# A change to a kernel

A Trainium2 kernel in raw Bass. Each change is traced through the code before it is run; then its result is given, and at the end why.

## The inputs

From the reference program:

~~~python
kernel_name = 'mk_lm_tower_d1_tok_ids768_r4_17db94'
~~~

The reference program's inputs, by name, type and shape:

~~~text
x: int32 [16, 512]
L0_tok_wte: float32 [50257, 192]
L0_tok_W_proj: float32 [512, 192]
L0_tok_ln_w: float32 [192]
L0_tok_ln_b: float32 [192]
L0_tok_W_val: float32 [512, 192]
L0_tok_W_out: float32 [192, 512]
L0_tok_trace0: float32 [8, 64, 64]
L0_attn_w_qkv: float32 [192, 576]
L0_attn_w_out: float32 [192, 192]
L0_ffn_w_fc: float32 [768, 192]
L0_ffn_b_fc: float32 [768]
L0_ffn_w_proj: float32 [192, 768]
L0_ffn_b_proj: float32 [192]
L0_ffn_alpha_e: float32 [3]
L0_ffn_alpha_r: float32 [3]
~~~

## The kernel

This version passes the check below. Parts that the changes do not touch are left out, as marked.

~~~python
from contextlib import ExitStack
import numpy as np
import concourse.bass as bass
from concourse import mybir
F32 = mybir.dt.float32
BF16 = mybir.dt.bfloat16
I32 = mybir.dt.int32
ACT = mybir.ActivationFunctionType
ALU = mybir.AluOpType
AX_X = mybir.AxisListType.X
P = 128
B, S, D = 16, 512, 192
C = D // 2
# ... lines 14 to 19 left out
NT = S // P
# ... lines 21 to 25 left out
EMBED = [96, 144, 192]
RATIO = [2, 3, 4]
QPARTS = [0, 0, 1, 0, 1, 2]
KPARTS = [0, 1, 0, 2, 1, 0]
ST = 6 * HD
# ... lines 31 to 57 stand in the diff
        eng.wait_ge(sem, value)
def wait_apart(eng, sem, value, passed):
    wait(eng, sem, value)
    if not isinstance(value, int):
        eng.sem_inc(passed, 1)
def tower(nc, ids, wte, wpT, wvT, wpN, woT, t0T, lnw, lnb, wqk, wout, w0T, bfc, w1T, bproj,
# ... lines 64 to 68 left out
    with ExitStack() as top:
        def sb(name, shape, dt, ctx=top):
            return ctx.enter_context(nc.sbuf_tensor(name, shape, dt))
        def sem(name):
            return top.enter_context(nc.semaphore(name))
        ps = top.enter_context(nc.psum_tensor("ps", [P, 8, 512], F32))
        ident = sb("ident", [P, P], F32)
        M = sb("M", [C, 2, D], F32)
# ... lines 77 to 80 left out
        wqk_s = sb("wqk_s", [C, 2, 2 * D], F32)
# ... lines 82 to 89 left out
        with ExitStack() as ph:
# ... lines 91 to 130 left out
            tr = [[ps[0:C, 2 * k + c, :].rearrange("p (t q) -> p t q", t=4) for c in range(2)] for k in range(2)]
            G_ps = [ps[0:C, 4, 0:D], ps[0:C + 1, 5, 0:D]]
            trace_ps = ps[0:TD, 6, :].rearrange("p (h q) -> p h q", h=TH)
            X_ps = ps[0:TD, 0:4, 0:2 * D]
            M_ps = ps[0:C, 4:6, 0:D]
# ... lines 136 to 139 left out
            def _(sp):
                sp.dma_start(idx[:, :], ids).then_inc(d_idx, 16)
                for to, of in ((lw[:, :], lnw), (lb[:, :], lnb), (wp[0:C, :, :], wpT), (wv[:, :, :], wvT),
                               (wpn[:, :, :], wpN), (wo[:, :, :], woT), (t0[:, :, :], t0T), (wqk_s[:, :, :], wqk),
                               (wout_s[:, :, :], wout)):
                    sp.dma_start(to, of).then_inc(d_const, 16)
                for to, of in ((w0[:, :, :], w0T), (w1[:, :, :], w1T), (b0[:, :], bfc),
                               (b1[:, :], bproj.to_broadcast([P, D]))):
                    sp.dma_start(to, of).then_inc(d_ffn, 16)
                sp.wait_ge(a_ln, 2 * NG)
                for b in range(B):
                    sp.dma_start(lnx_d[b, :, :, :], lnx[:, :, b * S:(b + 1) * S]).then_inc(d_lnx[b // 4], 16)
            @block.gpsimd
            def _(pool):
# ... lines 154 to 161 left out
                pool.memset(ident[:, :], 0.0).then_inc(g_const, 1)
                pool.memset(keeps[:, :], 1.0).then_inc(g_const, 1)
                pool.wait_ge(g_const, 3)
                pool.affine_select(out=ident[:, :], in_=ident[:, :], compare_op=ALU.not_equal, fill=1.0,
# ... lines 166 to 180 left out
            def _(act):
# ... lines 182 to 191 left out
                for i in range(2):
                    act.copy(G[0:C + i, i, :], G_ps[i]).then_inc(c_m, 1)
                act.wait_ge(t_m, 2)
                for i in range(2):
                    act.copy(U[:, i, :], ps[0:C, i, :]).then_inc(c_m, 1)
                act.wait_ge(t_m, 4)
                act.copy(X[:, :, :].rearrange("p (i h) e -> p i (h e)", h=2), X_ps).then_inc(c_m, 1)
                act.wait_ge(t_m, 5)
                act.copy(M[:, :, :], M_ps).then_inc(c_m, 1)
            @block.vector
            def _(dve):
# ... lines 203 to 211 left out
                dve.tensor_copy(wp[C:C + 1, 1, :], ps[C:C + 1, 6, :]).then_inc(v_wp, 1)
# ... lines 213 to 239 left out
            def _(pe):
                pe.wait_ge(v_bcol, 1)
                for c in range(2):
                    last = pe.matmul(ps[0:C + 1, 6, :], bcol[:, c, :], wp[0:C, c, :], start=(c == 0), stop=(c == 1))
# ... lines 244 to 247 left out
                def group(g, k):
                    pe.wait_ge(v_xn, 4 * g + 4)
                    wait(pe, a_ln, 2 * (g - 1))
                    for c in range(2):
                        for j in range(4):
                            last = pe.transpose(tr[k][c][:, j, :], xn[:, k, j, c * C:(c + 1) * C], ident[:, :])
# ... lines 254 to 270 left out
                for i in range(2):
                    for c in range(2):
                        last = pe.matmul(ps[0:C, i, :], G[0:C + c, c, i * C:(i + 1) * C], wp[0:C + c, c, :],
# ... lines 274 to 292 left out
        with ExitStack() as ph:
            lnxb = sb("lnxb", [C, 2, S], F32, ph)
# ... lines 295 to 300 left out
            zT = sb("zT", [C, 2, S], F32, ph)
            x = sb("x", [C, 4, S], F32, ph)
            rest = sb("rest", [C, 4, S], F32, ph)
            part = [sb(f"part{r}", [C, 4, S], BF16, ph) for r in range(3)]
            kaug = [sb(f"kaug{k}", [P, NT, NH, 2 * HD], F32, ph) for k in range(2)]
            mx = sb("mx", [P, NT, NH], F32, ph)
# ... lines 307 to 313 stand in the diff
            ar = sb("ar", [P, 3], F32, ph)
            a = sb("a", [P, 9], F32, ph)
            hm = sb("hm", [P, 9, HC], F32, ph)
            em = sb("em", [C, 1], F32, ph)
            hma = sb("hma", [P, 9, HC], F32, ph)
# ... lines 319 to 330 left out
            g_ones = sem("g_ones")
            d_x = sem("d_x")
# ... lines 333 to 337 left out
            t_h0, a_h0 = sem("t_h0"), sem("a_h0")
            v_s2, v_a2, v_v2, p_r2 = sem("v_s2"), sem("v_a2"), sem("v_v2"), sem("p_r2")
            v_z = sem("v_z")
            t_zt, a_zt = sem("t_zt"), sem("a_zt")
            t_pr, a_x = sem("t_pr"), sem("a_x")
            a_hi = sem("a_hi")
            p_rest, v_mid, p_lo = sem("p_rest"), sem("v_mid"), sem("p_lo")
            t_kt, a_kt = sem("t_kt"), sem("a_kt")
            t_mx, v_mx = sem("t_mx"), sem("v_mx")
            t_mt = sem("t_mt")
            v_mh, v_m = sem("v_mh"), sem("v_m")
# ... lines 349 to 351 left out
            v_rc, v_nm = sem("v_rc"), sem("v_nm")
            t_at, a_at = sem("t_at"), sem("a_at")
# ... lines 354 to 356 left out
            t_op, a_y = sem("t_op"), sem("a_y")
            mb = ps[:, 7, :]
            block = ph.enter_context(nc.Block())
            @block.sync
            def _(sp):
                def load_x(n):
                    wait_apart(sp, t_h0, 2 * n, passed)
                    sp.dma_start(lnxb[:, :, 1:S], lnx_d[bass.ds(n, 1), :, :, 0:S - 1].rearrange("o p c t -> (o p) c t")
                                 ).then_inc(d_x, 16)
                def store_h0(n):
                    wait_apart(sp, a_h0, 2 * n + 2, passed)
                    sp.dma_start(h0_d[bass.ds(n, 1), :, :].rearrange("o p m -> (o p) m"),
                                 h0[:, :, :].rearrange("p t e -> p (t e)")).then_inc(d_h0, 16)
                def store_part(n, r):
                    for g in range(3):
                        wait_apart(sp, d_st[g], 192 * n, passed)
                    sp.wait_ge((a_hi, v_mid, p_lo)[r], (4, 2, 2)[r] * (n + 1))
                    sp.dma_start(parts_d[r, :, :].rearrange("(c p) t -> p c t", p=C),
                                 part[r][:, :, :]).then_inc(d_pt[r], 16)
                def load_stacks(n, par, g, part_no):
                    wait_apart(sp, d_pt[part_no], 16 * n + 16, passed)
                    wait(sp, t_qk, STEPS * (n - 2) + 8 * (g + 1))
                    for which, parts, stack in ((0, QPARTS, qs[par]), (1, KPARTS, ks[par])):
                        for r in range(6):
                            if parts[r] == part_no:
                                rows = parts_d[part_no, which * D + 64 * g:which * D + 64 * (g + 1), :]
                                sp.dma_start(stack[HD * r:HD * (r + 1), 4 * g:4 * g + 4, :],
                                             rows.rearrange("(h d) t -> d h t", d=HD)).then_inc(d_st[g], 16)
                def load_max(n, par, lot):
                    lo, hi = LOTS[lot]
                    sp.wait_ge(v_m, 2 * n + lot + 1)
                    wait(sp, t_qk, STEPS * (n - 1))
                    for r in range(2):
                        sp.dma_start(qs[par][ST + r:ST + r + 1, lo:hi, :], mrow[lot][:, r, :]).then_inc(d_m[lot], 16)
                def store_y(n):
                    wait_apart(sp, a_y, 2 * n + 2, passed)
                    sp.dma_start(y_d[bass.ds(n, 1), :, :].rearrange("o p m -> (o p) m"),
                                 y[:, :, :].rearrange("p t e -> p (t e)")).then_inc(d_y, 16)
                def sequence(b, par, ahead=True, first=False, front=True, last=False):
                    load_max(b, par, 1)
                    if front:
# ... lines 398 to 400 left out
                    if front:
                        for r in range(3):
                            store_part(b + 2, r)
                            load_stacks(b + 2, par, 0, r)
                    if not last:
                        load_max(b + 1, 1 - par, 0)
                    if not first:
                        store_y(b - 1)
                    if front:
                        for g in (1, 2):
                            for r in range(3):
# ... lines 412 to 418 stand in the diff
                load_x(1)
                for r in range(3):
                    store_part(0, r)
                for g in range(3):
# ... lines 423 to 428 left out
                for k in range(1, 4):
                    sp.wait_ge(d_lnx[k], 64)
# ... lines 431 to 434 left out
                sequence(0, 0, first=True)
                sequence(1, 1)
                with sp.Fori(1, B // 2 - 2) as it:
# ... lines 438 to 441 left out
                sequence(B - 2, 0, ahead=False, front=False)
                sequence(B - 1, 1, ahead=False, front=False, last=True)
                store_y(B - 1)
                sp.wait_ge(d_h0, 16 * B)
                sp.wait_ge(d_y, 16 * B)
            @block.gpsimd
            def _(pool):
                def norm(n):
                    pool.wait_ge(v_v2, n + 1)
                    pool.tensor_tensor(rstd2[:, :], ve2[:, :], half[:, :], ALU.pow).then_inc(p_r2, 1)
                def split(n):
                    for w in range(2):
                        pool.wait_ge(a_hi, 4 * n + 2 * w + 2)
                        wait(pool, v_mid, 2 * n)
                        pool.tensor_tensor(rest[:, 2 * w:2 * w + 2, :], x[:, 2 * w:2 * w + 2, :],
                                           part[0][:, 2 * w:2 * w + 2, :], ALU.subtract).then_inc(p_rest, 1)
                    for w in range(2):
                        pool.wait_ge(v_mid, 2 * n + w + 1)
                        wait(pool, d_pt[2], 16 * n)
                        pool.tensor_tensor(part[2][:, 2 * w:2 * w + 2, :], rest[:, 2 * w:2 * w + 2, :],
                                           part[1][:, 2 * w:2 * w + 2, :], ALU.subtract).then_inc(p_lo, 1)
                pool.memset(lnxb[:, :, 0:1], 0.0).then_inc(g_ones, 1)
                pool.wait_ge(g_ones, 1)
                pool.memset(ks[0][ST:ROWS, :, :], 1.0).then_inc(g_ones, 1)
                for k in range(2):
                    pool.wait_ge(g_ones, 2 + k)
                    pool.memset(kaug[k][:, :, :, HD:2 * HD], 1.0).then_inc(g_ones, 1)
                pool.wait_ge(g_ones, 4)
# ... lines 470 to 481 left out
                for n in range(2):
                    norm(n)
# ... lines 484 to 487 left out
                pool.memset(ks[1][ST:ROWS, :, :], 1.0).then_inc(g_ones, 1)
                pool.wait_ge(g_ones, 5)
                norm(2)
                split(2)
                with pool.Fori(3, B) as n:
                    norm(n)
# ... lines 494 to 518 stand in the diff
                    act.copy(kaug[par][:, :, 6 * c:6 * c + 6, 0:HD],
                             mb[:, 0:NT * C].rearrange("p (t h d) -> p t h d", t=NT, h=6)).then_inc(a_kt, 1)
                def y_copy(n, i):
                    act.wait_ge(t_op, 2 * n + i + 1)
                    wait(act, d_y, 16 * n)
                    act.copy(y[:, 2 * i:2 * i + 2, :],
                             mb[:, 0:2 * D].rearrange("p (t e) -> p t e", t=2)).then_inc(a_y, 1)
                def exp(b, s):
                    u = s // 4
                    act.wait_ge(t_qk, STEPS * b + s + 1)
                    if s % 4 == 0:
                        wait(act, t_pv, 6 * b + u - 1)
                    act.activation(E[:, u % 2, s % 4, :, :], ps[:, 2 * (s % 2):2 * (s % 2) + 2, :], ACT.Exp,
                                   scale=SCALE).then_inc(a_exp, 1)
                def o_copy(n, g):
                    act.wait_ge(t_pv, 6 * n + 2 * g + 2)
                    wait(act, t_to, 3 * n + g)
                    act.copy(o[:, :], ps[:, 6, :]).then_inc(a_o, 1)
                def aT_copy(n, c):
                    act.wait_ge(t_at, 2 * n + c + 1)
                    wait(act, t_op, 2 * n)
                    act.copy(aT[:, c, :], mb[0:C, :]).then_inc(a_at, 1)
                def sequence(b, par, main=True, first=False, front=True, last=False):
                    for s in range(STEPS):
                        if main:
                            exp(b, s)
                            if s in (VALUES_AT[1], VALUES_AT[3]):
                                o_copy(b, s // 8 - 1)
# ... lines 547 to 570 stand in the diff
                sequence(0, 0, first=True)
                sequence(1, 1)
                with act.Fori(1, B // 2 - 2) as it:
                    sequence(2 * it, 0)
# ... lines 575 to 577 left out
                sequence(B - 2, 0, front=False)
                sequence(B - 1, 1, front=False, last=True)
                o_copy(B - 1, 2)
                for c in range(2):
                    aT_copy(B - 1, c)
                for i in range(2):
                    y_copy(B - 1, i)
            @block.vector
            def _(dve):
                def norm(n, i):
                    dve.wait_ge(a_h0, 2 * n + i + 1)
                    for t in (2 * i, 2 * i + 1):
                        dve.bn_stats(st2[:, t, :], h0[:, t, :]).then_inc(v_s2, 1)
                    if i == 1:
                        wait_apart(dve, v_s2, NT * n + NT, passed)
                        for t in range(NT):
                            dve.bn_aggr(mv2[:, t, :], st2[:, t, :]).then_inc(v_a2, 1)
                        dve.wait_ge(v_a2, NT * n + NT)
                        dve.tensor_scalar(ve2[:, :], mv2[:, :, 1], EPS, None, ALU.add).then_inc(v_v2, 1)
                def normalise(n):
                    dve.wait_ge(p_r2, n + 1)
                    wait(dve, t_zt, 2 * n)
                    for t in range(NT):
                        dve.tensor_scalar(z[:, t, :], h0[:, t, :], mv2[:, t, 0:1], rstd2[:, t:t + 1],
                                          ALU.subtract, ALU.mult).then_inc(v_z, 1)
                def middle(n, w):
                    dve.wait_ge(p_rest, 2 * n + w + 1)
                    wait(dve, d_pt[1], 16 * n)
                    dve.tensor_copy(part[1][:, 2 * w:2 * w + 2, :], rest[:, 2 * w:2 * w + 2, :]).then_inc(v_mid, 1)
                def maxima(n, k):
                    dve.wait_ge(t_mx, MAXIMA * n + k + 1)
                    if k % (8 * NT) == 0:
                        wait(dve, t_mt, 2 * n - 1 + k // (8 * NT))
                    dve.tensor_reduce(mx[:, k % NT, k // NT:k // NT + 1], ps[:, 4 + k % 2, :], AX_X,
                                      ALU.max).then_inc(v_mx, 1)
                def max_rows(n, lot):
                    rows, heads = mrow[lot], LOTS[lot][1] - LOTS[lot][0]
                    dve.wait_ge(t_mt, 2 * n + lot + 1)
                    wait(dve, d_m[lot], 32 * n)
                    dve.tensor_scalar(rows[:, 0, :], mb[0:heads, :], -1.0, None, ALU.mult).then_inc(v_mh, 1)
# ... lines 618 to 630 stand in the diff
                def step(ins):
                    chain[0] += 1
                    ins.then_inc(v_mix, 1)
                    dve.wait_ge(v_mix, chain[0])
# ... lines 635 to 663 left out
                def sequence(b, par, main=True, first=False, front=True, last=False):
                    k = 0
                    for s in range(STEPS):
                        counts = (MAX_AT if main else MAX_ALONE)[s]
                        for place in range(5):
# ... lines 669 to 684 stand in the diff
                                for _ in range(counts[place]):
                                    maxima(b + 1, k)
                                    k += 1
                        if main and first and s % 2 == 0:
# ... lines 689 to 692 left out
                for i in range(2):
                    norm(0, i)
                normalise(0)
                for w in range(2):
                    middle(0, w)
                sequence(-1, 1, main=False, first=True)
                sequence(0, 0, first=True)
                mix_end()
                sequence(1, 1)
                with dve.Fori(1, B // 2 - 2) as it:
                    sequence(2 * it, 0)
                    sequence(2 * it + 1, 1)
                sequence(B - 4, 0)
# ... lines 706 to 748 stand in the diff
                def max_scores(n, par, k):
                    h, t = k // NT, k % NT
                    if k % (4 * NT) == 0:
                        pe.wait_ge(d_st[h // 4], 192 * n + 192)
                    wait(pe, v_mx, MAXIMA * n + k - 1)
                    pe.matmul(ps[:, 4 + k % 2, :], qs[par][0:ST, h, t * P:(t + 1) * P], ks[par][0:ST, h, :],
                              start=True, stop=True).then_inc(t_mx, 1)
                def max_transpose(n, lot):
                    lo, hi = LOTS[lot]
                    pe.wait_ge(v_mx, MAXIMA * n + NT * hi)
                    for t in range(NT):
                        last = pe.transpose(mb[0:hi - lo, t * P:(t + 1) * P], mx[:, t, lo:hi], ident[:, :])
                    last.then_inc(t_mt, 1)
                def scores(b, par, s):
# ... lines 763 to 765 left out
                    wait(pe, a_exp, STEPS * b + s - 1)
                    for i in range(2):
                        t = 2 * (s // 4 % 2) + i
                        last = pe.matmul(ps[:, 2 * (s % 2) + i, :], ks[par][0:ROWS, h, t * P:(t + 1) * P],
                                         qs[par][0:ROWS, h, :], start=True, stop=True)
                    last.then_inc(t_qk, 1)
                def values(b, par, u, i):
                    if i == 0:
                        if u == 0:
                            pe.wait_ge(a_kt, 2 * b + 2)
                        if u % 2 == 0:
                            wait(pe, a_o, 3 * b + u // 2)
                        pe.wait_ge(a_exp, STEPS * b + 4 * u + 4)
                    t = 2 * (u % 2) + i
                    for j in range(4):
                        last = pe.matmul(ps[32 * j:32 * j + 32, 6, :], kaug[par][:, t, 4 * (u // 2) + j, :],
                                         E[:, u % 2, j, i, :], start=(t == 0), stop=(t == NT - 1))
                    if i == 1:
                        last.then_inc(t_pv, 1)
                def o_transpose(n, g):
                    pe.wait_ge(a_o, 3 * n + g + 1)
# ... lines 787 to 806 stand in the diff
                    if t == 1:
                        last.then_inc(t_op, 1)
                def sequence(b, par, main=True, first=False, front=True, last=False):
                    k = 0
                    for s in range(STEPS):
                        counts = (MAX_AT if main else MAX_ALONE)[s]
                        def max_products(place):
                            if not last:
                                for j in range(counts[place]):
                                    max_scores(b + 1, 1 - par, k + sum(counts[:place]) + j)
                        if main:
                            scores(b, par, s)
                        max_products(0)
                        for i in range(2):
                            if s in VALUES_AT and main:
                                values(b, par, VALUES_AT.index(s), i)
                            if s == LAST_VALUES_AT and not first:
                                values(b - 1, 1 - par, 5, i)
                            max_products(1 + i)
                        if s == LATE_MAX_AT and main:
                            if first:
                                pe.wait_ge(v_m, 2 * b + 1)
# ... lines 829 to 907 stand in the diff
                sequence(1, 1)
                with pe.Fori(1, B // 2 - 2) as it:
                    sequence(2 * it, 0)
                    sequence(2 * it + 1, 1)
                sequence(B - 4, 0)
                sequence(B - 3, 1)
                sequence(B - 2, 0, front=False)
                sequence(B - 1, 1, front=False, last=True)
                for i in range(2):
                    values(B - 1, 1, 5, i)
# ... lines 918 to 925 stand in the diff
            hin = [sb(f"hin{k}", [P, NT, D], F32, ph) for k in range(2)]
            yin = [sb(f"yin{k}", [P, NT, D], F32, ph) for k in range(2)]
            hs = sb("hs", [P, NT, D], F32, ph)
            hb = [sb(f"hb{k}", [P, NT, D], F32, ph) for k in range(2)]
# ... lines 930 to 948 left out
            def _(sp):
                def load(n, k):
                    wait(sp, f_h, n - 1)
                    for to, of in ((hin[k], h0_d), (yin[k], y_d)):
                        sp.dma_start(to[:, :, :].rearrange("p t e -> p (t e)"),
                                     of[bass.ds(n, 1), :, :].rearrange("o p m -> (o p) m")).then_inc(f_ld[k], 16)
                def store(n, k):
                    wait_apart(sp, f_res, 2 * n + 2, passed)
                    sp.dma_start(out[bass.ds(n, 1), :, :].rearrange("o (t p) e -> p (o t) e", p=P),
# ... lines 958 to 960 left out
                with sp.Fori(0, B // 2 - 1) as it:
# ... lines 962 to 966 left out
                for k in range(2):
                    sp.wait_ge(f_out[k], 16 * (B // 2))
# ... lines 969 to 978 left out
            def _(act):
                def z_copy(n, k, c):
                    act.wait_ge(f_zt, 2 * n + c + 1)
                    act.copy(fzT[k][:, c, :], ps[0:C, 4 + c, :]).then_inc(f_zc, 1)
                def gelu(n, k, m):
                    act.wait_ge(f_up, HC * n + m + 1)
                    if m == 0:
                        wait(act, f_dn, 2 * (n - 1))
                    act.activation(act_s[k][:, m, :], ps[:, (2 * k + m) % 4, :], ACT.Gelu_apprx_tanh,
# ... lines 988 to 1003 left out
            def _(dve):
                def norm(n, k):
                    dve.wait_ge(f_ld[k], 16 * (n - k) + 32)
                    wait(dve, f_hb, NT * n)
                    wait(dve, f_z, NT * n)
                    dve.tensor_tensor(hs[:, :, :], hin[k][:, :, :], yin[k][:, :, :], ALU.add).then_inc(f_h, 1)
                    dve.wait_ge(f_h, n + 1)
                    for t in range(NT):
                        dve.bn_stats(st3[:, t, :], hs[:, t, :]).then_inc(f_st, 1)
                    wait_apart(dve, f_st, NT * n + NT, passed)
                    for t in range(NT):
                        dve.bn_aggr(mv3[:, t, :], st3[:, t, :]).then_inc(f_ag, 1)
                    dve.wait_ge(f_ag, NT * n + NT)
                    dve.tensor_scalar(ve3[:, :], mv3[:, :, 1], EPS, None, ALU.add).then_inc(f_var, 1)
                    dve.wait_ge(f_rstd, n + 1)
                    wait(dve, f_zt, 2 * n)
                    for t in range(NT):
                        dve.tensor_scalar(fz[:, t, :], hs[:, t, :], mv3[:, t, 0:1], rstd3[:, t:t + 1],
                                          ALU.subtract, ALU.mult).then_inc(f_z, 1)
                def result(n, k, i):
                    dve.wait_ge(f_dn, 2 * n + i + 1)
                    if i == 0:
                        dve.wait_ge(f_hb, NT * n + NT)
                        wait(dve, f_out[k], 8 * (n - k))
                    dve.tensor_tensor(res[k][:, 2 * i:2 * i + 2, :],
                                      ps[:, 6 + i, 0:2 * D].rearrange("p (t e) -> p t e", t=2),
                                      hb[k][:, 2 * i:2 * i + 2, :], ALU.add).then_inc(f_res, 1)
                norm(0, 0)
                norm(1, 1)
                for k in range(2):
                    for i in range(2):
                        result(k, k, i)
                    norm(2 + k, k)
                with dve.Fori(1, B // 2 - 1) as it:
                    for k in range(2):
                        for i in range(2):
                            result(2 * it + k, k, i)
                        norm(2 * it + k + 2, k)
# ... lines 1042 to 1045 left out
            def _(pe):
                def z_transpose(n, k, c):
                    pe.wait_ge(f_z, NT * n + NT)
                    wait(pe, f_zc, 2 * n)
                    for t in range(NT):
                        last = pe.transpose(ps[0:C, 4 + c, t * P:(t + 1) * P], fz[:, t, c * C:(c + 1) * C], ident[:, :])
                    last.then_inc(f_zt, 1)
                def up(n, k, m):
                    if m == 0:
                        pe.wait_ge(f_zc, 2 * n + 2)
                    wait(pe, f_act, HC * n + m - 3)
                    for c in range(2):
                        last = pe.matmul(ps[:, (2 * k + m) % 4, :], w0[:, c, m * P:(m + 1) * P], fzT[k][:, c, :],
                                         start=(c == 0), stop=(c == 1))
                    last.then_inc(f_up, 1)
                def down(n, k, i):
                    wait(pe, f_res, 2 * (n - 1) + i + 1)
                    for t in range(2):
                        for m in range(HC):
                            if i == 0 and t == 0:
                                pe.wait_ge(f_act, HC * n + m + 1)
                            last = pe.matmul(ps[:, 6 + i, t * D:(t + 1) * D],
# ... lines 1068 to 1070 left out
                def sequence(n, k, last=False):
                    for m in range(HC):
                        up(n, k, m)
                        if m in (3, 4) and not last:
                            z_transpose(n + 1, 1 - k, m - 3)
                    for i in range(2):
                        down(n, k, i)
                for c in range(2):
                    z_transpose(0, 0, c)
# ... lines 1080 to 1116 left out
~~~

## The check

Each version is built for the chip and then run in the instruction-level simulator with its race detector on. The run must end, and the outputs must be finite and agree with the reference within bounds. A version can fail by a data race, a semaphore race, a deadlock, NaN or inf, wrong values, a read of memory that it has not written, or a refusal by the build. The simulator fills memory that was never written with NaN and refuses most reads of bytes that still belong to an earlier tile. The race detector takes semaphore waits and drains, with what follows from them, as order. Queue order serves between TensorE's matmuls and transposes, except in the row-tile case below; on another engine it does not order a compute instruction's write after an earlier compute instruction's read, whatever the distance. It also counts as data races, when nothing orders them, two engines on one PSUM bank and 32-partition quadrant, reads included; two matmuls from different row tiles of one tiling mode into one bank and quadrant; and two Pool instructions in which different Q7 cores both read or both write the same 16 partitions, the cores being counted from each operand's start partition. A wait on an engine's compute instruction covers its earlier compute instructions. Most reads of SBUF or PSUM bytes last written under another tensor's name are refused, padding included.

## Change 1, to the kernel above

~~~diff
--- before.py
+++ after.py
@@ -31,27 +31,26 @@
 MAXIMA = NH * NT
 STEPS = 24
 LATE_MAX_AT = 0
-H0_AT = (1, 2)
-KEYS_AT = (3, 4)
+KEYS_AT = (1, 3)
+H0_AT = (2, 4)
 LAST_SUMS_AT = 5
 NORM_AT = (7, 8)
-PROJECT_AT = (9, 10, 11, 12)
-HEADS_AT = (13, 14)
-SUMS_AT = (15, 20)
-OUT_AT = (16, 17)
-EARLY_MAX_AT = 18
+PROJECT_AT = (9, 11, 13, 15)
+HEADS_AT = (10, 14)
+SUMS_AT = (12, 20)
+EARLY_MAX_AT = 16
+OUT_AT = (17, 19)
 VALUES_AT = (6, 10, 14, 18, 22)
 LAST_VALUES_AT = 1
 MAX_AT = [(1, 0, 0, 0, 0)] * STEPS
-for _s in (1, 10):
-    MAX_AT[_s] = (1, 1, 1, 1, 0)
-for _s in (6, 14, 18, 22):
-    MAX_AT[_s] = (1, 1, 0, 0, 1)
-for _s in (2, 9, 11, 12):
+for _s in (LAST_VALUES_AT,) + VALUES_AT:
+    MAX_AT[_s] = (1, 1, 1, 0, 0)
+for _s in H0_AT + OUT_AT:
+    MAX_AT[_s] = (1, 0, 0, 1, 0)
+for _s in PROJECT_AT:
     MAX_AT[_s] = (1, 0, 0, 1, 1)
-for _s in OUT_AT:
-    MAX_AT[_s] = (1, 0, 0, 1, 0)
-MAX_ALONE = [(0, 0, 0, 0, 12) if 13 <= s < 17 else (0, 0, 0, 0, 0) for s in range(STEPS)]
+assert sum(sum(counts) for counts in MAX_AT) == MAXIMA
+MAX_ALONE = [(0, 0, 0, 0, 12) if 11 <= s < 15 else (0, 0, 0, 0, 0) for s in range(STEPS)]
 LOTS = [(0, 8), (8, NH)]
 def wait(eng, sem, value):
     if not (isinstance(value, int) and value <= 0):
@@ -307,7 +306,7 @@
             mrow = [sb(f"mrow{k}", [hi - lo, 2, S], BF16, ph) for k, (lo, hi) in enumerate(LOTS)]
             o = sb("o", [P, S], F32, ph)
             recip = sb("recip", [P, NT, 4, 1], F32, ph)
-            at = sb("at", [P, NT, D], F32, ph)
+            at = [sb(f"at{k}", [P, NT, D], F32, ph) for k in range(2)]
             aT = sb("aT", [C, 2, S], F32, ph)
             y = sb("y", [P, NT, D], F32, ph)
             ae = sb("ae", [P, 3], F32, ph)
@@ -412,7 +411,6 @@
                                 load_stacks(b + 2, par, g, r)
                 sp.dma_start(ae[:, :], al_e.to_broadcast([P, 3])).then_inc(d_al, 16)
                 sp.dma_start(ar[:, :], al_r.to_broadcast([P, 3])).then_inc(d_al, 16)
-                sp.wait_ge(g_ones, 1)
                 sp.wait_ge(d_lnx[0], 64)
                 load_x(0)
                 store_h0(0)
@@ -494,25 +492,26 @@
                     split(n)
             @block.scalar
             def _(act):
-                def h0_copy(n, i):
+                def h0_copy(n, i, bank=7):
                     act.wait_ge(t_h0, 2 * n + i + 1)
                     if i == 0:
                         wait(act, v_z, NT * n)
                         wait(act, d_h0, 16 * n)
                     act.copy(h0[:, 2 * i:2 * i + 2, :],
-                             mb[:, 0:2 * D].rearrange("p (t e) -> p t e", t=2)).then_inc(a_h0, 1)
-                def zT_copy(n, c):
+                             ps[:, bank, 0:2 * D].rearrange("p (t e) -> p t e", t=2)).then_inc(a_h0, 1)
+                def zT_copy(n, c, bank=7):
                     act.wait_ge(t_zt, 2 * n + c + 1)
                     wait(act, t_pr, 4 * n)
-                    act.copy(zT[:, c, :], mb[0:C, :]).then_inc(a_zt, 1)
-                def x_copy(n, c):
+                    act.copy(zT[:, c, :], ps[0:C, bank, :]).then_inc(a_zt, 1)
+                def x_copy(n, c, bank=7):
                     act.wait_ge(t_pr, 4 * n + c + 1)
                     if c == 0:
                         wait(act, p_rest, 2 * n)
                         wait(act, t_kt, 2 * n)
                         wait(act, d_pt[0], 16 * n)
-                    act.copy(x[:, c, :], mb[0:C, :]).then_inc(a_x, 1)
-                    act.copy(part[0][:, c, :], mb[0:C, :]).then_inc(a_hi, 1)
+                    act.copy(x[:, c, :], ps[0:C, bank, :]).then_inc(a_x, 1)
+                    act.wait_ge(a_x, 4 * n + c + 1)
+                    act.copy(part[0][:, c, :], x[:, c, :]).then_inc(a_hi, 1)
                 def k_copy(n, par, c):
                     act.wait_ge(t_kt, 2 * n + c + 1)
                     wait(act, t_pv, 6 * (n - 1))
@@ -547,24 +546,23 @@
                         if s == LAST_VALUES_AT and not first:
                             o_copy(b - 1, 2)
                         if s in H0_AT and front:
-                            h0_copy(b + 2, s - H0_AT[0])
+                            h0_copy(b + 2, H0_AT.index(s))
                         if s in KEYS_AT and not last:
-                            k_copy(b + 1, 1 - par, s - KEYS_AT[0])
+                            k_copy(b + 1, 1 - par, KEYS_AT.index(s))
                         if s in NORM_AT and front:
-                            zT_copy(b + 2, s - NORM_AT[0])
+                            zT_copy(b + 2, NORM_AT.index(s))
                         if s in PROJECT_AT and front:
-                            x_copy(b + 2, s - PROJECT_AT[0])
+                            x_copy(b + 2, PROJECT_AT.index(s))
                         if s in HEADS_AT and not first:
-                            aT_copy(b - 1, s - HEADS_AT[0])
+                            aT_copy(b - 1, HEADS_AT.index(s))
                         if s in OUT_AT and not first:
-                            y_copy(b - 1, s - OUT_AT[0])
-                act.wait_ge(g_ones, 4)
+                            y_copy(b - 1, OUT_AT.index(s))
                 for i in range(2):
-                    h0_copy(0, i)
+                    h0_copy(0, i, bank=4 + i)
                 for c in range(2):
-                    zT_copy(0, c)
+                    zT_copy(0, c, bank=6 + c)
                 for c in range(4):
-                    x_copy(0, c)
+                    x_copy(0, c, bank=c)
                 sequence(-1, 1, main=False, first=True)
                 for k in range(4):
                     act.wait_ge(d_lnx[k], 64)
@@ -618,13 +616,13 @@
                     dve.wait_ge(v_mh, 2 * n + lot + 1)
                     dve.scalar_tensor_tensor(out=rows[:, 1, :], in0=mb[0:heads, :], scalar=-1.0, in1=rows[:, 0, :],
                                              op0=ALU.mult, op1=ALU.subtract).then_inc(v_m, 1)
-                def weigh(n, g):
+                def weigh(n, par, g):
                     heads = mb[:, :].rearrange("p (t h c) -> p t h c", t=NT, h=4)
                     dve.wait_ge(t_to, 3 * n + g + 1)
                     dve.reciprocal(recip[:, :, :, :], heads[:, :, :, HD:HD + 1]).then_inc(v_rc, 1)
                     dve.wait_ge(v_rc, 3 * n + g + 1)
-                    wait(dve, t_at, 2 * n)
-                    dve.tensor_tensor(at[:, :, 64 * g:64 * (g + 1)].rearrange("p t (h d) -> p t h d", h=4),
+                    wait(dve, t_at, 2 * (n - 1))
+                    dve.tensor_tensor(at[par][:, :, 64 * g:64 * (g + 1)].rearrange("p t (h d) -> p t h d", h=4),
                                       heads[:, :, :, 0:HD], recip[:, :, :, :].to_broadcast([P, NT, 4, HD]),
                                       ALU.mult).then_inc(v_nm, 1)
                 chain = [0]
@@ -669,16 +667,16 @@
                             if place == 4:
                                 if s == LATE_MAX_AT and main:
                                     max_rows(b, 1)
-                                if s in (H0_AT[1], H0_AT[1] + 1) and front:
-                                    norm(b + 2, s - H0_AT[1])
+                                if s in (H0_AT[0] + 1, H0_AT[1] + 1) and front:
+                                    norm(b + 2, (s - H0_AT[0]) // 2)
                                 if s == H0_AT[1] + 2 and front:
                                     normalise(b + 2)
                                 if s == LAST_SUMS_AT and not first:
-                                    weigh(b - 1, 2)
-                                if s in (PROJECT_AT[3], PROJECT_AT[3] + 2) and front:
-                                    middle(b + 2, (s - PROJECT_AT[3]) // 2)
+                                    weigh(b - 1, 1 - par, 2)
+                                if s in (PROJECT_AT[1] + 2, PROJECT_AT[3] + 2) and front:
+                                    middle(b + 2, (s - PROJECT_AT[1]) // 4)
                                 if s in SUMS_AT and main:
-                                    weigh(b, SUMS_AT.index(s))
+                                    weigh(b, par, SUMS_AT.index(s))
                                 if s == EARLY_MAX_AT and not last:
                                     max_rows(b + 1, 0)
                             if not last:
@@ -706,43 +704,32 @@
                 sequence(B - 3, 1)
                 sequence(B - 2, 0, front=False)
                 sequence(B - 1, 1, front=False, last=True)
-                weigh(B - 1, 2)
+                weigh(B - 1, 1, 2)
             @block.tensor
             def _(pe):
-                def h0_tiles(n, i, t):
-                    if t == 0:
-                        if i == 0:
-                            pe.wait_ge(d_x, 16 * n + 16)
-                        else:
-                            pe.wait_ge(a_h0, 2 * n + 1)
+                def h0_tiles(n, i, t, bank=7):
+                    if i == 0 and t == 0:
+                        pe.wait_ge(d_x, 16 * n + 16)
                     for c in range(2):
-                        last = pe.matmul(mb[:, t * D:(t + 1) * D], lnxb[:, c, (2 * i + t) * P:(2 * i + t + 1) * P],
-                                         M[:, c, :], start=(c == 0), stop=(c == 1))
+                        last = pe.matmul(ps[:, bank, t * D:(t + 1) * D],
+                                         lnxb[:, c, (2 * i + t) * P:(2 * i + t + 1) * P], M[:, c, :],
+                                         start=(c == 0), stop=(c == 1))
                     if t == 1:
                         last.then_inc(t_h0, 1)
-                def z_transpose(n, c):
-                    if c == 0:
-                        pe.wait_ge(v_z, NT * n + NT)
-                    else:
-                        pe.wait_ge(a_zt, 2 * n + 1)
+                def z_transpose(n, c, bank=7):
+                    pe.wait_ge(v_z, NT * n + NT)
                     for t in range(NT):
-                        last = pe.transpose(mb[0:C, t * P:(t + 1) * P], z[:, t, c * C:(c + 1) * C], ident[:, :])
+                        last = pe.transpose(ps[0:C, bank, t * P:(t + 1) * P], z[:, t, c * C:(c + 1) * C], ident[:, :])
                     last.then_inc(t_zt, 1)
-                def project(n, c, k):
+                def project(n, c, k, bank=7):
                     if k == 0:
-                        if c == 0:
-                            pe.wait_ge(a_zt, 2 * n + 2)
-                        else:
-                            pe.wait_ge(a_hi, 4 * n + c)
-                    last = pe.matmul(mb[0:C, :], wqk_s[:, k, c * C:(c + 1) * C], zT[:, k, :],
+                        pe.wait_ge(a_zt, 2 * n + 2)
+                    last = pe.matmul(ps[0:C, bank, :], wqk_s[:, k, c * C:(c + 1) * C], zT[:, k, :],
                                      start=(k == 0), stop=(k == 1))
                     if k == 1:
                         last.then_inc(t_pr, 1)
                 def k_transpose(n, c):
-                    if c == 0:
-                        pe.wait_ge(a_x, 4 * n + 4)
-                    else:
-                        pe.wait_ge(a_kt, 2 * n + 1)
+                    pe.wait_ge(a_x, 4 * n + 4)
                     for t in range(NT):
                         last = pe.transpose(mb[:, t * C:(t + 1) * C], x[:, 2 + c, t * P:(t + 1) * P], ident[0:C, 0:C])
                     last.then_inc(t_kt, 1)
@@ -787,20 +774,14 @@
                     for t in range(NT):
                         last = pe.transpose(mb[:, t * P:(t + 1) * P], o[:, t * P:(t + 1) * P], ident[:, :])
                     last.then_inc(t_to, 1)
-                def a_transpose(n, c):
-                    if c == 0:
-                        pe.wait_ge(v_nm, 3 * n + 3)
-                    else:
-                        pe.wait_ge(a_at, 2 * n + 1)
+                def a_transpose(n, par, c):
+                    pe.wait_ge(v_nm, 3 * n + 3)
                     for t in range(NT):
-                        last = pe.transpose(mb[0:C, t * P:(t + 1) * P], at[:, t, c * C:(c + 1) * C], ident[:, :])
+                        last = pe.transpose(mb[0:C, t * P:(t + 1) * P], at[par][:, t, c * C:(c + 1) * C], ident[:, :])
                     last.then_inc(t_at, 1)
                 def out_tiles(n, i, t):
                     if t == 0:
-                        if i == 0:
-                            pe.wait_ge(a_at, 2 * n + 2)
-                        else:
-                            pe.wait_ge(a_y, 2 * n + 1)
+                        pe.wait_ge(a_at, 2 * n + 2)
                     for c in range(2):
                         last = pe.matmul(mb[:, t * D:(t + 1) * D], aT[:, c, (2 * i + t) * P:(2 * i + t + 1) * P],
                                          wout_s[:, c, :], start=(c == 0), stop=(c == 1))
@@ -829,79 +810,93 @@
                             else:
                                 pe.wait_ge(v_nm, 3 * b - 1)
                             max_transpose(b, 1)
+                        if s in KEYS_AT and not last:
+                            if s == KEYS_AT[0] and main:
+                                pe.wait_ge(v_m, 2 * b + 2)
+                            elif s == KEYS_AT[1] and front:
+                                pe.wait_ge(a_h0, 2 * (b + 2) + 1)
+                            elif s == KEYS_AT[1]:
+                                pe.wait_ge(a_kt, 2 * (b + 1) + 1)
+                            k_transpose(b + 1, KEYS_AT.index(s))
                         if s in H0_AT and front:
-                            if s == H0_AT[0]:
-                                if main:
-                                    pe.wait_ge(v_m, 2 * b + 2)
-                                else:
-                                    pe.wait_ge(a_hi, 4)
-                            h0_tiles(b + 2, s - H0_AT[0], 0)
+                            i = H0_AT.index(s)
+                            pe.wait_ge(a_kt, 2 * (b + 1) + i + 1)
+                            h0_tiles(b + 2, i, 0)
                             max_products(3)
-                            h0_tiles(b + 2, s - H0_AT[0], 1)
-                        if s in KEYS_AT and not last:
+                            h0_tiles(b + 2, i, 1)
+                        if s == LAST_SUMS_AT and not first:
                             if front:
                                 pe.wait_ge(a_h0, 2 * (b + 2) + 2)
+                            elif not last:
+                                pe.wait_ge(a_kt, 2 * (b + 1) + 2)
                             else:
                                 pe.wait_ge(v_m, 2 * b + 2)
-                            k_transpose(b + 1, s - KEYS_AT[0])
-                        if s == LAST_SUMS_AT and not first:
-                            if last:
-                                pe.wait_ge(v_m, 2 * b + 2)
-                            else:
-                                pe.wait_ge(a_kt, 2 * (b + 1) + 2)
                             o_transpose(b - 1, 2)
                         if s in NORM_AT and front:
-                            if first:
-                                pe.wait_ge(a_kt, 2 * (b + 1) + 2)
+                            if s == NORM_AT[1]:
+                                pe.wait_ge(a_zt, 2 * (b + 2) + 1)
+                            elif not first:
+                                pe.wait_ge(v_nm, 3 * b)
+                            z_transpose(b + 2, NORM_AT.index(s))
+                        if s in PROJECT_AT and front:
+                            c = PROJECT_AT.index(s)
+                            if c in (1, 3) and not first:
+                                pe.wait_ge(a_at, 2 * (b - 1) + c // 2 + 1)
+                            elif c == 2 and main:
+                                pe.wait_ge(v_nm, 3 * b + 1)
+                            elif c > 0:
+                                pe.wait_ge(a_x, 4 * (b + 2) + c)
+                            project(b + 2, c, 0)
+                            max_products(3)
+                            project(b + 2, c, 1)
+                        if s in HEADS_AT and not first:
+                            c = HEADS_AT.index(s)
+                            if front:
+                                pe.wait_ge(a_x, 4 * (b + 2) + 2 * c + 1)
+                            elif c == 1:
+                                pe.wait_ge(v_nm, 3 * b + 1)
+                            a_transpose(b - 1, 1 - par, c)
+                        if s == SUMS_AT[0] and main:
+                            if front:
+                                pe.wait_ge(a_x, 4 * (b + 2) + 2)
                             else:
-                                pe.wait_ge(v_nm, 3 * b)
-                            z_transpose(b + 2, s - NORM_AT[0])
-                        if s in PROJECT_AT and front:
-                            project(b + 2, s - PROJECT_AT[0], 0)
-                            max_products(3)
-                            project(b + 2, s - PROJECT_AT[0], 1)
-                        if s in HEADS_AT and not first:
+                                pe.wait_ge(a_at, 2 * (b - 1) + 1)
+                            o_transpose(b, 0)
+                        if s == EARLY_MAX_AT and not last:
                             if front:
-                                pe.wait_ge(a_hi, 4 * (b + 2) + 4)
-                            a_transpose(b - 1, s - HEADS_AT[0])
-                        if s == SUMS_AT[0] and main:
-                            if first:
-                                pe.wait_ge(a_hi, 4 * (b + 2) + 4)
+                                pe.wait_ge(a_x, 4 * (b + 2) + 4)
                             else:
                                 pe.wait_ge(a_at, 2 * b)
-                            o_transpose(b, 0)
+                            max_transpose(b + 1, 0)
                         if s in OUT_AT and not first:
-                            pe.wait_ge(v_nm, 3 * b + 1)
-                            out_tiles(b - 1, s - OUT_AT[0], 0)
+                            if s == OUT_AT[1]:
+                                pe.wait_ge(a_y, 2 * b - 1)
+                            elif not last:
+                                pe.wait_ge(v_m, 2 * b + 3)
+                            i = OUT_AT.index(s)
+                            out_tiles(b - 1, i, 0)
                             max_products(3)
-                            out_tiles(b - 1, s - OUT_AT[0], 1)
-                        if s == EARLY_MAX_AT and not last:
-                            if not main:
-                                pe.wait_ge(a_hi, 4 * (b + 2) + 4)
-                            elif first:
-                                pe.wait_ge(v_nm, 3 * b + 1)
+                            out_tiles(b - 1, i, 1)
+                        if s == SUMS_AT[1] and main:
+                            if first:
+                                pe.wait_ge(v_m, 2 * b + 3)
                             else:
                                 pe.wait_ge(a_y, 2 * b)
-                            max_transpose(b + 1, 0)
-                        if s == SUMS_AT[1] and main:
-                            if last:
-                                pe.wait_ge(a_y, 2 * b)
-                            else:
-                                pe.wait_ge(v_m, 2 * b + 3)
                             o_transpose(b, 1)
                         if (s in H0_AT + PROJECT_AT and not front) or (s in OUT_AT and first):
                             max_products(3)
                         max_products(4)
                         k += sum(counts)
-                pe.wait_ge(g_ones, 4)
+                pe.wait_ge(g_ones, 1)
                 for i in range(2):
                     for t in range(2):
-                        h0_tiles(0, i, t)
+                        h0_tiles(0, i, t, bank=4 + i)
                 for c in range(2):
-                    z_transpose(0, c)
+                    z_transpose(0, c, bank=6 + c)
                 for c in range(4):
                     for k in range(2):
-                        project(0, c, k)
+                        project(0, c, k, bank=c)
+                pe.wait_ge(a_zt, 2)
                 sequence(-1, 1, main=False, first=True)
                 pe.wait_ge(g_ones, 5)
                 sequence(0, 0, first=True)
@@ -918,8 +913,10 @@
                 pe.wait_ge(v_nm, 3 * B - 1)
                 o_transpose(B - 1, 2)
                 for c in range(2):
-                    a_transpose(B - 1, c)
+                    wait(pe, a_at, c and 2 * (B - 1) + 1)
+                    a_transpose(B - 1, 1, c)
                 for i in range(2):
+                    wait(pe, a_y, i and 2 * (B - 1) + 1)
                     for t in range(2):
                         out_tiles(B - 1, i, t)
         with ExitStack() as ph:
~~~

### Trace

1. Hunks in order.
   - Schedule constants and `MAX_AT`, `MAX_ALONE` move.
   - `at` becomes two buffers.
   - SP loses `sp.wait_ge(g_ones, 1)`.
   - ACT copies take a `bank`; `x_copy` now fills `part[0]` from `x`, after a wait on `a_x`.
   - ACT sequence uses `.index(s)`; its `g_ones` wait goes; the prologue uses banks 0-7.
   - DVE `weigh` takes `par` and waits `t_at` at `2 * (n - 1)`; norm, normalise and middle move.
   - PE helpers lose their inner bank 7 waits; `sequence` is reordered with explicit waits; `g_ones` drops from 4 to 1; the tail gains waits.

2. Do the counts still agree? Steps 1, 6, 10, 14, 18, 22 give 18; steps 2, 4, 17, 19 give 8; steps 9, 11, 13, 15 give 12; the other ten give 10. The sum is 48, and `MAX_ALONE` gives 4*12 = 48. MAXIMA is 48, since it is `NH * NT`, with 12 heads (`6 * c + 6`, c to 1) and 4 tiles. No set overlaps another that would overwrite its entry. Place 3 is issued in the H0, PROJECT or OUT block, or by the closing `if` when the block is skipped, so PE and DVE keep the same k order.

3. Does `max_transpose(b + 1, 0)` at s=16 have its maxima? It waits `v_mx` at 48n+32. Products through s=15 number 1+3+2+1+2+1+3+1+1+3+3+3+1+3+3+3 = 34. DVE runs `max_rows(b + 1, 0)` in place 4 of s=16, after them. Closed. In sequence(-1) all 48 come by s=14.

4. Is bank 7 always drained before its next writer? Middle trip, not first, front:
   - s=0 `max_transpose(b,1)` waits `v_nm` 3b-1, the `weigh(b-1,1)` reader.
   - s=1 `k_transpose` 0 waits `v_m` 2b+2.
   - s=2 `h0_tiles` 0 waits `a_kt` 2(b+1)+1.
   - s=3 waits `a_h0` 2(b+2)+1; s=4 waits `a_kt` 2(b+1)+2; s=5 `o_transpose(b-1,2)` waits `a_h0` 2(b+2)+2.
   - s=7 waits `v_nm` 3b; s=8 waits `a_zt`; s=9 waits `a_zt` 2n+2.
   - s=10 `a_transpose` 0 waits `a_x` +1; s=11 waits `a_at` 2(b-1)+1; s=12 waits `a_x` +2; s=13 waits `v_nm` 3b+1; s=14 waits `a_x` +3; s=15 waits `a_at` 2(b-1)+2; s=16 waits `a_x` +4.
   - s=17 waits `v_m` 2b+3; s=19 waits `a_y` 2b-1; s=20 waits `a_y` 2b.
   Each names the preceding reader. `a_x` suffices because bank 7 is now read only by the `x` copy.

5. Edge trips.
   - b=-1: s=1 needs only `a_x` 4; the previous bank 7 reader, `zT_copy(0,1)`, is covered by `pe.wait_ge(a_zt, 2)`. s=7 relies on `v_z` 8, which follows both `a_h0` copies through `norm`. Projects 1-3 wait `a_x` 5, 6, 7.
   - b=0: s=0 waits `v_m` 1; s=12 waits `a_x` 10; s=13 waits `v_nm` 1; s=20 waits `v_m` 3.
   - b=14, no front: s=3 takes `a_kt`; s=10 follows `v_nm` 3n+3 inside `a_transpose`; s=12 waits `a_at` 2(b-1)+1; s=14 waits `v_nm` 3b+1; s=16 waits `a_at` 2b.
   - b=15: s=5 waits `v_m` 2b+2; s=17 has `a_at` 2n+2 in `out_tiles`. The tail waits `a_at` 29+2=31 and `a_y` 31 between its halves. Closed.

6. Do the prologue banks collide? h0 uses 4 and 5, z uses 6 and 7, projections use 0-3, so each PE write and ACT read sits in its own bank. Reuse: max scores take 4 and 5 after `a_zt` 2, an ACT increment later than the h0 copies; scores take 0-3 after `k_transpose(0)` waited `a_x` 4; values take bank 6 after `a_zt` 2. The PSUM rule of the Trainium skill, guarding by bank and quadrant, is met.

7. Is `x` safe now that `part[0]` reads it? `act.wait_ge(a_x, 4 * n + c + 1)` orders the read after the write, as the same engine needs. The next overwrite waits `p_rest` 2n; Pool's subtraction waited `a_hi` for both pairs, so the earlier ACT reads of `x` are finished too. fp32 to bf16 gives the same high part as the PSUM copy did. Closed.

8. Does the double `at` hold? `weigh(n, 0)` at s=12 precedes `a_transpose(n-1, 1)` at s=14, but they use opposite parities. The same buffer was last read by n-2, whose `t_at` ends at 2(n-2)+2 = 2(n-1), exactly the wait. `weigh(b - 1, 1 - par, 2)`, `a_transpose(b - 1, 1 - par, c)` and the tail's 1 for B-1=15 agree. `recip` reuse is guarded, because each later `o_transpose` comes after a `v_nm` wait. The extra 4*192*4 = 3072 bytes per partition is small; the full total cannot be formed, as declarations are left out.

9. What did the removed `g_ones` waits protect? `lnxb[:, :, 0:1]` is disjoint from the DMA's `1:S`, and PE waits `g_ones` 1 before reading. `k_copy` writes `0:HD` while the memset writes `HD:2 * HD`. `max_scores` reads `ks` rows `0:ST` only. Readers of the ones, scores and values of sequence 0, stand behind `pe.wait_ge(g_ones, 5)`. Pool waits between its memsets, so no threshold is met by another increment.

10. Could the new order deadlock?
    - At s=1 ACT does `o_copy(b-1,2)` and then `k_copy`, which waits `t_pv` 6b from `values(b-1,5)`; PE issues that before `k_transpose` in the same step. PE's `v_m` 2b+2 comes from DVE s=0.
    - DVE `norm` at s=3 and 5 indexes 0 and 1 and follows the copies of s=2 and 4; `normalise` at s=6 precedes `z_transpose` at s=7.
    - `middle` at s=13 and 17 gives (13-11)//4=0 and 6//4=1; these need `a_hi` from s=11 and 15, already issued by then.
    - `weigh` at s=12 needs `o_copy` at s=10, whose values are issued at s=10; at s=20, the copy at s=18.
    - SP's `load_max(b+1, ..., 0)` follows `p_lo`, which needs DVE s=17 and not sequence b+1.
    - b=-1: PE's products from s=11 need the stacks of sequence 0. SP's visible lines store part 0 and then loop over g; the rest of that startup is left out.
    No printed cycle appears.

11. Other reuses: `h0_copy` waits `v_z`, covering the DVE reads of `h0`; `zT_copy` waits `t_pr` 4n; `aT_copy` waits `t_op` 2n; `maxima` at k=0 and 32 waits `t_mt` 2n-1 and 2n. All survive the move.

12. Weighing: no fault was met. The riskiest access is the `part[0]` read of `x` with bank 7 released on `a_x`, closed by `act.wait_ge(a_x, 4 * n + c + 1)` and the `p_rest` wait. The left-out SP startup and space total are residual risk. A pass is forecast.

Verdict before the run: it passes the check (chance of passing: 88 in 100).

### Result

The version passed the check.

## Why change 1 passed

A near version deadlocked:

~~~text
DeadlockException: Deadlock detected!
simulate(): machine quiescent with 15 timeline(s) still parked — deadlock:
  Core 0: DVE waits for PE, PE waits for DVE.
  The program has branches, so an instruction said to be still to come may never run.
  Core 0: DVE is stuck at I-3381 (TensorTensor, kernel.py:625): t_at (Sem169) is 1 and must be >= 2. PE I-5169 (Matmult, kernel.py:780) wou
~~~

From that version to this one (the hunks that bear on the fault; 2 others are left out):

~~~diff
--- before.py
+++ after.py
@@ -307,5 +307,5 @@
             o = sb("o", [P, S], F32, ph)
             recip = sb("recip", [P, NT, 4, 1], F32, ph)
-            at = sb("at", [P, NT, D], F32, ph)
+            at = [sb(f"at{k}", [P, NT, D], F32, ph) for k in range(2)]
             aT = sb("aT", [C, 2, S], F32, ph)
             y = sb("y", [P, NT, D], F32, ph)
@@ -617,11 +617,11 @@
                     dve.scalar_tensor_tensor(out=rows[:, 1, :], in0=mb[0:heads, :], scalar=-1.0, in1=rows[:, 0, :],
                                              op0=ALU.mult, op1=ALU.subtract).then_inc(v_m, 1)
-                def weigh(n, g):
+                def weigh(n, par, g):
                     heads = mb[:, :].rearrange("p (t h c) -> p t h c", t=NT, h=4)
                     dve.wait_ge(t_to, 3 * n + g + 1)
                     dve.reciprocal(recip[:, :, :, :], heads[:, :, :, HD:HD + 1]).then_inc(v_rc, 1)
                     dve.wait_ge(v_rc, 3 * n + g + 1)
-                    wait(dve, t_at, 2 * n)
-                    dve.tensor_tensor(at[:, :, 64 * g:64 * (g + 1)].rearrange("p t (h d) -> p t h d", h=4),
+                    wait(dve, t_at, 2 * (n - 1))
+                    dve.tensor_tensor(at[par][:, :, 64 * g:64 * (g + 1)].rearrange("p t (h d) -> p t h d", h=4),
                                       heads[:, :, :, 0:HD], recip[:, :, :, :].to_broadcast([P, NT, 4, HD]),
                                       ALU.mult).then_inc(v_nm, 1)
@@ -673,9 +673,9 @@
                                     normalise(b + 2)
                                 if s == LAST_SUMS_AT and not first:
-                                    weigh(b - 1, 2)
+                                    weigh(b - 1, 1 - par, 2)
                                 if s in (PROJECT_AT[1] + 2, PROJECT_AT[3] + 2) and front:
                                     middle(b + 2, (s - PROJECT_AT[1]) // 4)
                                 if s in SUMS_AT and main:
-                                    weigh(b, SUMS_AT.index(s))
+                                    weigh(b, par, SUMS_AT.index(s))
                                 if s == EARLY_MAX_AT and not last:
                                     max_rows(b + 1, 0)
@@ -775,8 +775,8 @@
                         last = pe.transpose(mb[:, t * P:(t + 1) * P], o[:, t * P:(t + 1) * P], ident[:, :])
                     last.then_inc(t_to, 1)
-                def a_transpose(n, c):
+                def a_transpose(n, par, c):
                     pe.wait_ge(v_nm, 3 * n + 3)
                     for t in range(NT):
-                        last = pe.transpose(mb[0:C, t * P:(t + 1) * P], at[:, t, c * C:(c + 1) * C], ident[:, :])
+                        last = pe.transpose(mb[0:C, t * P:(t + 1) * P], at[par][:, t, c * C:(c + 1) * C], ident[:, :])
                     last.then_inc(t_at, 1)
                 def out_tiles(n, i, t):
@@ -856,5 +856,5 @@
                             elif c == 1:
                                 pe.wait_ge(v_nm, 3 * b + 1)
-                            a_transpose(b - 1, c)
+                            a_transpose(b - 1, 1 - par, c)
                         if s == SUMS_AT[0] and main:
                             if front:
~~~

The place that could break is step 13 of a PE sequence. `project(b + 2, 2, 0)` sits behind `pe.wait_ge(v_nm, 3 * b + 1)`, which `weigh(b, par, 0)` at s=12 supplies. `a_transpose(b - 1, 1 - par, 1)` comes only at s=14, later on the same in-order PE stream. So `weigh(b, par, 0)` must not need that transpose.

`wait(dve, t_at, 2 * (n - 1))` keeps this right. For n=1 it is 0 and skipped. For later n it asks for both transposes of n-2, issued during sequence n-1. Two `at` buffers make the earlier write safe, because a_transpose(n-1, ...) reads the other parity.

The near version had one `at` and `wait(dve, t_at, 2 * n)`. At n=0 the wait is skipped. At n=1 it needs 2, but only the transpose of s=10 has run. The message fits: DVE I-3381, a TensorTensor, is stuck with `t_at` at 1 and "must be >= 2". The cut message does not print PE's own wait; it is likely `v_nm` >= 4 at s=13, while the increment DVE lacks is the s=14 transpose, likely I-5169.

The deciding rule comes from the code: a wait must not need an increment issued behind a wait on its own result. The message confirms the cycle.

The trace in hindsight. The forecast was right. Step 8 decided it: it recounted 2(n-2)+2 = 2(n-1) and noted that weigh(n, 0) at s=12 precedes a_transpose(n-1, 1) at s=14 on opposite parities. Step 10, on deadlock, tied that `weigh` only to `o_copy` and did not set its `t_at` wait against PE's `v_nm` wait at s=13, so the nearest cycle was closed only in effect. Step 12 ranked another access as riskiest.



Steps 8 and 10 left the space total and the SP startup open, resting on left-out lines; the pass settles both for the build and the simulator. A run on the chip: not run.

To carry over. When a schedule moves a consumer's write ahead of the last read of the previous round's buffer, check whether the reading engine first waits on that write's result. If it does, one buffer with a full-drain wait makes a cycle; with two buffers, recount the wait one round back.
